# A change to a kernel

A Trainium2 kernel in Tile for eight cores. Each change is traced through the code before it is run; then its result is given, and at the end why.

## The inputs

From the reference program:

~~~python
kernel_name = 'mk_conv_preact_d1_conv_nhwc64_5c4015'
_drawn_inputs = setup_float32
def setup_float32(seed: int = 0):
    np.random.seed(seed)
    _w = jnp.asarray
    def _rec_inputs():
        import jax
        import jax.numpy as jnp
        _gk = jax.random.key(0)
        x = -0.0004039 + 1 * jax.random.normal(jax.random.fold_in(_gk, 1), (1, 512, 384, 64), jnp.float32)
        return x
    x = _rec_inputs()
    def _L0_conv_setup():
        import jax, jax.numpy as jnp
        import numpy as np
        INF = 1000000000.0
        EPS = 1e-05
        def layer_norm(x, g, b):
            mu = jnp.mean(x, axis=-1, keepdims=True)
            var = jnp.mean(jnp.square(x - mu), axis=-1, keepdims=True)
            return (x - mu) * jax.lax.rsqrt(var + EPS) * g + b
        key = jax.random.key(0)
        ks = jax.random.split(key, 12)
        B, S, N = (1, 512, 384)
        c_in, c_hid, c_z, H = (64, 32, 128, 8)
        d = c_hid * H
        sc = lambda fan: 1.0 / np.sqrt(fan)
        return {'m': jax.random.normal(ks[0], (B, S, N, c_in), jnp.float32), 'z': jax.random.normal(ks[1], (B, N, N, c_z), jnp.float32), 'mask': jnp.ones((B, N, N), jnp.float32), 'gamma_m': jnp.ones((c_in,), jnp.float32), 'beta_m': jnp.zeros((c_in,), jnp.float32), 'gamma_z': jnp.ones((c_z,), jnp.float32), 'beta_z': jnp.zeros((c_z,), jnp.float32), 'w_z': jax.random.normal(ks[2], (c_z, H), jnp.float32) * sc(c_z), 'b_z': jnp.zeros((H,), jnp.float32), 'w_v': jax.random.normal(ks[3], (c_in, d), jnp.float32) * sc(c_in), 'b_v': jnp.zeros((d,), jnp.float32), 'w_g': jax.random.normal(ks[4], (c_in, d), jnp.float32) * sc(c_in), 'b_g': jnp.zeros((d,), jnp.float32), 'w_o': jax.random.normal(ks[5], (d, c_in), jnp.float32) * sc(d), 'b_o': jnp.zeros((c_in,), jnp.float32)}
    _L0_conv_all = _L0_conv_setup()
    _L0_conv_in = {k: v for k, v in _L0_conv_all.items() if k in ('z', 'mask', 'gamma_m', 'beta_m', 'gamma_z', 'beta_z', 'w_z', 'b_z', 'w_v', 'b_v', 'w_g', 'b_g', 'w_o', 'b_o', )}
    del _L0_conv_all
    return {
        "x": x,
        "L0_conv_z": _L0_conv_in["z"],
        "L0_conv_mask": _L0_conv_in["mask"],
        "L0_conv_gamma_m": _L0_conv_in["gamma_m"],
        "L0_conv_beta_m": _L0_conv_in["beta_m"],
        "L0_conv_gamma_z": _L0_conv_in["gamma_z"],
        "L0_conv_beta_z": _L0_conv_in["beta_z"],
        "L0_conv_w_z": _L0_conv_in["w_z"],
        "L0_conv_b_z": _L0_conv_in["b_z"],
        "L0_conv_w_v": _L0_conv_in["w_v"],
        "L0_conv_b_v": _L0_conv_in["b_v"],
        "L0_conv_w_g": _L0_conv_in["w_g"],
        "L0_conv_b_g": _L0_conv_in["b_g"],
        "L0_conv_w_o": _L0_conv_in["w_o"],
        "L0_conv_b_o": _L0_conv_in["b_o"],
    }
def setup_float32(seed=0):
    import zlib
    import numpy as np
    out = dict(_drawn_inputs(seed))
    spreads = {'L0_conv_gamma_m': (1.0, 0.6),
     'L0_conv_beta_m': (0.0, 0.1),
     'L0_conv_gamma_z': (1.0, 0.6),
     'L0_conv_beta_z': (0.0, 2.0),
     'L0_conv_b_z': (0.0, 2.0),
     'L0_conv_b_v': (0.0, 0.1),
     'L0_conv_b_g': (0.0, 2.0),
     'L0_conv_b_o': (0.0, 0.1)}
    factors = {}
    for name, (base, spread) in spreads.items():
        noise = np.random.default_rng([zlib.crc32(name.encode()), seed]).standard_normal(out[name].shape)
        drawn = base * np.exp(spread * noise) if base else spread * noise
        out[name] = jnp.asarray(drawn.astype(out[name].dtype))
    for name, factor in factors.items():
        out[name] = (out[name] * factor).astype(out[name].dtype)
    return out
def setup_inputs():
    return {k: jnp.asarray(v).astype(jnp.bfloat16) for k, v in setup_float32(0).items()}
~~~

## The kernel

This version passes the check below. Lines that stand in the diff are not repeated here, as marked.

~~~python
from contextlib import ExitStack
import ml_dtypes
import numpy as np
from concourse import mybir
from concourse.libnrt import ArmIdentity
from concourse.replica_groups import get_dma_mask_from_physical
BF = mybir.dt.bfloat16
F32 = mybir.dt.float32
ET = mybir.EngineType
AF = mybir.ActivationFunctionType
OP = mybir.AluOpType
AX = mybir.AxisListType
S = 64
# ... lines 14 to 22 stand in the diff
    return {
        "x": (None, c, None, None),
        "L0_conv_z": (None, c, None, None),
        "L0_conv_mask": (None, c, None),
    }
def _arm_of_logical():
    return {a.logical: a for a in (ArmIdentity(k, n=128) for k in range(128))}
def kernel(tc, ins, outs):
    nc = tc.nc
    out = outs[0]
    x = ins["x"]
    z = ins["L0_conv_z"]
    mask = ins["L0_conv_mask"]
    arms = _arm_of_logical()
    P64 = np.eye(64) - 1.0 / 64
    P128 = np.eye(128) - 1.0 / 128
    idx = np.arange(128)
    grp = ((idx[:, None] % 64) // 2 == (idx[None, :] % 64) // 2) / 32.0
    pbd = np.kron(np.eye(2), P64)
    pdup = np.concatenate([np.concatenate([P64, P64], 1)] * 2, 0)
    cf = np.concatenate([P128, grp, pbd, pdup], 1).astype(np.float32)
    hot = np.zeros((128, 2, 32))
    for par in range(2):
        for uh in range(2):
            hot[64 * uh:64 * uh + 64, par, 2 * par + uh] = 1.0 / 64
    onesz = np.zeros((128, 4, 32))
    for s_ in range(4):
        onesz[:, s_, 8 * s_:8 * s_ + 8] = 1.0 / 128
    spread = np.zeros((128, 2, 2, 128))
    for hf in range(2):
        for mi2 in range(2):
            for uh in range(2):
                for par in range(2):
                    spread[64 * hf + 32 * mi2 + 2 * par + uh, mi2, uh, 64 * par:64 * par + 64] = 1.0
    sel = np.zeros((128, 3, 4, 4, 8))
    for g_ in range(3):
        for sub in range(4):
            for t_ in range(4):
                sel[16 * g_ + 4 * sub + t_, g_, t_, sub, :] = 1.0
    cb = np.concatenate([a.reshape(128, -1) for a in (hot, onesz, spread, sel)], 1).astype(ml_dtypes.bfloat16)
    cf_t = nc.inline_tensor(cf, name="tab_f32")
    cb_t = nc.inline_tensor(cb, name="tab_bf16")
    with ExitStack() as st:
        cp = st.enter_context(tc.sbuf_pool(name="consts", bufs=1))
# ... lines 67 to 76 stand in the diff
            return vp.tile([128, 3072], BF, tag="v", name=name)
        def col(name):
            return ins["L0_conv_" + name][:].rearrange("(p o) -> p o", o=1)
        nc.scalar.preload_act_table_set("natural_log_exp_and_others")
        identt = cp.tile([128, 128], BF, name="ident")
        nc.gpsimd.memset(identt[:], 0.0)
        nc.gpsimd.affine_select(out=identt[:], in_=identt[:], compare_op=OP.not_equal, fill=1.0, base=0,
                                pattern=[[-1, 128]], channel_multiplier=1)
        ident = identt[:]
        XC = 8
        xa = []
        for i in range(S // XC):
            t = big.tile([96, XC * 256], BF, tag=f"xa{i}", name="xa")
            nc.sync.dma_start(out=t[:].rearrange("p (s f) -> p s f", s=XC),
                              in_=x[0, i * XC:(i + 1) * XC].rearrange("s (p j) c -> p s (j c)", j=4))
            xa.append(t[:].rearrange("p (s j c) -> p s j c", s=XC, j=4))
        vecs = cp.tile([128, 9], BF, name="vecs")
        wz = cp.tile([128, 8], BF, name="wz")
        wvg = cp.tile([64, 512], BF, name="wvg")
        wo = cp.tile([128, 2, 64], BF, name="wo")
        bo = cp.tile([128, 64], BF, name="bo")
        mk = cp.tile([48, N], BF, name="mk")
        cfs = cp.tile([128, 512], F32, name="cfs")
        cbs = cp.tile([128, cb.shape[1]], BF, name="cbs")
        nc.sync.dma_start(out=wz[:], in_=ins["L0_conv_w_z"][:, :])
        nc.sync.dma_start(out=cfs[:], in_=cf_t[:, :])
        nc.sync.dma_start(out=cbs[:], in_=cb_t[:, :])
        nc.sync.dma_start(out=wvg[:, 0:256], in_=ins["L0_conv_w_v"][:, :])
        nc.sync.dma_start(out=wvg[:, 256:512], in_=ins["L0_conv_w_g"][:, :])
        nc.gpsimd.dma_start(out=vecs[:, 2:3], in_=col("gamma_z"))
        nc.gpsimd.dma_start(out=vecs[0:64, 0:1], in_=col("gamma_m"))
        nc.gpsimd.dma_start(out=vecs[0:64, 1:2], in_=col("beta_m"))
        nc.gpsimd.dma_start(out=vecs[:, 3:4], in_=col("beta_z"))
        nc.gpsimd.dma_start(out=vecs[:, 8:9], in_=ins["L0_conv_b_z"][:].rearrange("(o h e) -> o h e", o=1, e=1).to_broadcast([16, 8, 1]))
        nc.gpsimd.dma_start(out=vecs[:, 4:6], in_=ins["L0_conv_b_v"][:].rearrange("(g p) -> p g", g=2))
        nc.gpsimd.dma_start(out=vecs[:, 6:8], in_=ins["L0_conv_b_g"][:].rearrange("(g p) -> p g", g=2))
        p128 = cfs[:, 0:128]
        grpm = cfs[:, 128:256]
        pbdm = cfs[:, 256:384]
        pdupm = cfs[:, 384:512]
        hots = cbs[:, 0:64].rearrange("p (s m) -> p s m", s=2)
        onesz_s = cbs[:, 64:192].rearrange("p (s m) -> p s m", s=4)
# ... lines 119 to 140 stand in the diff
            for uu in range(4):
                for j in range(4):
                    for par in range(2):
                        o_ = (uu % 2) * 384 + j * 96
                        nc.tensor.transpose(pt[64 * par:64 * par + 64, uu // 2, o_:o_ + 96], xa[u4][:, 2 * uu + par, j, :], ident[0:96, 0:96])
            u0 = u4 * 4
            nc.scalar.copy(out=xT[:, u0:u0 + 2, :].rearrange("p u (n j) -> p u j n", j=4),
# ... lines 148 to 289 stand in the diff
                xc = bank2("xc")
                for uh in range(2):
                    for par in range(2):
                        nc.tensor.matmul(xc[64 * uh:64 * uh + 64, par, 0:N], w1[64 * par:64 * par + 64, :],
                                         xT[64 * par:64 * par + 64, 2 * m + uh, :], start=True, stop=True)
# ... lines 295 to 308 stand in the diff
            bc = bank2("bc")
            for uh in range(2):
# ... lines 311 to 354 stand in the diff
            s0 = sum(CHUNKS[:ch])
            for arm in tc.SwitchCoreId([ET.Pool, ET.SP], n=128):
                r = arm.logical % 8
                root = arms[arm.logical - r]
                if r != 0:
                    cc.remote_dma(stag[ch][r].rearrange("s p f -> p s f"), ost[:],
                                  remote_sem=cc.sems[2 + ch], pid=root.pa.pnc, routing_id=root.pa.rid,
                                  dma_engine_mask=get_dma_mask_from_physical(arm.pa.phys, root.pa.phys))
                else:
                    cc.wait_entry_barrier(synchronizes=[stag[ch][:]])
                    n = sum(get_dma_mask_from_physical(arms[arm.logical + k].pa.phys, arm.pa.phys).bit_count() for k in range(1, 8))
                    nc.sync.dma_start(out=out[0, s0:s0 + sc].rearrange("s (p j) c -> p s (j c)", p=128), in_=ost[:])
                    cc.wait_inc(cc.sems[2 + ch], n, acquire=[stag[ch][:]])
                    for k in range(1, 8):
# ... lines 369 to 411 stand in the diff
                    for hg in range(2):
                        nc.tensor.matmul(po[:, par * 192 + j * 64:par * 192 + j * 64 + 64],
                                         og[:, hg, par, :].rearrange("p (n j) -> p j n", j=3)[:, j, :],
# ... lines 415 to 426 stand in the diff
~~~

## The check

Each version is built for the chip and then run in the instruction-level simulator with its race detector on. The run must end, and the outputs must be finite and agree with the reference within bounds. A version can fail by a data race, a semaphore race, a deadlock, NaN or inf, wrong values, a read of memory that it has not written, or a refusal by the build. The simulator fills memory that was never written with NaN and refuses most reads of bytes that still belong to an earlier tile. Tile gives a tile its slot at its first write; tiles of one tag take their slots in the order in which the code first writes them, while other ready work may be reordered; a deadlock over slots is found when the kernel is built. The race detector takes semaphore waits and drains, with what follows from them, as order. Queue order serves between TensorE's matmuls and transposes, except in the row-tile case below; on another engine it does not order a compute instruction's write after an earlier compute instruction's read, whatever the distance. It also counts as data races, when nothing orders them, two engines on one PSUM bank and 32-partition quadrant, reads included; two matmuls from different row tiles of one tiling mode into one bank and quadrant; and two Pool instructions in which different Q7 cores both read or both write the same 16 partitions, the cores being counted from each operand's start partition. A wait on an engine's compute instruction covers its earlier compute instructions. Most reads of SBUF or PSUM bytes last written under another tensor's name are refused, padding included.

## Change 1, to the kernel above

~~~diff
--- before.py
+++ after.py
@@ -14,9 +14,9 @@
 N = 384
 NQ = 48
 H = 8
-CHUNKS = [8] * 7 + [4, 4]
-VBUFS = 9
-LOOKAHEAD = 8
+CHUNKS = [8] * 7 + [4, 2, 2]
+VBUFS = 7
+LOOKAHEAD = 4
 NOSYNC = mybir.DependencyInfo(mybir.DependencyClass.NoSync, mybir.DependencyReason.DATA)
 def input_shard_spec():
     c = ("core_a", "core_b", "hbm")
@@ -67,10 +67,14 @@
         big = st.enter_context(tc.sbuf_pool(name="big", bufs=1))
         vp = st.enter_context(tc.sbuf_pool(name="vp", bufs=VBUFS))
         lp = st.enter_context(tc.sbuf_pool(name="lp", bufs=2))
-        psA = st.enter_context(tc.psum_pool(name="psA", bufs=4))
         psB = st.enter_context(tc.psum_pool(name="psB", bufs=2))
+        ps0 = ExitStack()
+        psC = ps0.enter_context(tc.psum_pool(name="psC", bufs=3))
+        psM = ps0.enter_context(tc.psum_pool(name="psM", bufs=1))
         def bank(name, dt=F32, w=512):
-            return psA.tile([128, w], dt, tag="a1", name=name)
+            return psM.tile([128, w], dt, tag="m1", name=name)
+        def accbank(name):
+            return psC.tile([128, 512], F32, tag="acc", name=name)
         def bank2(name, dt=F32, w=512):
             return psB.tile([128, 2, w], dt, tag="b2", name=name)
         def vtile(name):
@@ -119,22 +123,24 @@
         spreads = cbs[:, 192:704].rearrange("p (a u m) -> p a u m", a=2, u=2)
         sels = cbs[:, 704:1088].rearrange("p (g m) -> p g m", g=3)
         stats_all = cp.tile([128, 8, 2], F32, name="stats_all")
-        w_all = big.tile([128, 8, 3, H, NQ], BF, name="w_all")
+        w_all = big.tile([128, 3, 8, 3, H, 16], BF, name="w_all")
         stag = [nc.dram_tensor(f"stag{i}", [8, sc, 128, 192], BF, kind="Internal") for i, sc in enumerate(CHUNKS)]
         cc = st.enter_context(tc.collective(
             replica_groups=[list(range(8))],
-            shared_outs=[stats_all[:], w_all[:]] + [t[:] for t in stag],
-            sems=2 + len(CHUNKS)))
+            shared_outs=[stats_all[:]] + [w_all[:, g_] for g_ in range(3)] + [t[:] for t in stag],
+            sems=4 + len(CHUNKS)))
         zts = [vtile("zt") for _ in range(6)]
         def zload(c8):
             nc.sync.dma_start(out=zts[c8][:].rearrange("p (q f) -> p q f", q=8),
                               in_=z[0, c8 * 8:c8 * 8 + 8].rearrange("q (p j) c -> p q (j c)", j=3))
-        for c8 in range(3):
+        nc.sync.dma_start(out=mk[:], in_=mask[0])
+        for c8 in range(6):
             zload(c8)
-        nc.sync.dma_start(out=mk[:], in_=mask[0])
+        st.enter_context(tc.manual_schedule(engines={ET.PE, ET.Activation, ET.DVE}))
         xT = big.tile([128, 32, N], BF, name="xT")
-        bst = cp.tile([128, 24, 6], F32, name="bst")
-        acc = cp.tile([128, 2, 8], F32, name="acc")
+        bst = cp.tile([128, 28, 6], F32, name="bst")
+        acc = cp.tile([128, 2, 4], F32, name="acc")
+        nbn = 0
         junk = cp.tile([128, N], BF, name="junk")
         for u4 in range(8):
             pt = bank2("xt", BF, 1024)
@@ -148,142 +154,97 @@
                            in_=pt[:, 0, 0:768].rearrange("p (u j n) -> p u j n", u=2, j=4))
             nc.scalar.copy(out=xT[:, u0 + 2, :].rearrange("p (n j) -> p j n", j=4),
                            in_=pt[:, 1, 0:384].rearrange("p (j n) -> p j n", j=4))
-            nc.scalar.activation(out=xT[:, u0 + 3, :].rearrange("p (n j) -> p j n", j=4),
-                                 in_=pt[:, 1, 384:768].rearrange("p (j n) -> p j n", j=4), func=AF.Copy, accum_out=acc[:, 0, u4:u4 + 1])
-            nc.scalar.activation(out=junk[:], in_=pt[:, 1, 384:768], func=AF.Square, accum_out=acc[:, 1, u4:u4 + 1])
-            for uu in range(3):
-                lastbn = nc.vector.bn_stats(out=bst[:, u4 * 3 + uu, :], in_=xT[:, u0 + uu, :])
+            dst = xT[:, u0 + 3, :].rearrange("p (n j) -> p j n", j=4)
+            src = pt[:, 1, 384:768].rearrange("p (j n) -> p j n", j=4)
+            if u4 % 2:
+                nc.scalar.activation(out=dst, in_=src, func=AF.Copy, accum_out=acc[:, 0, u4 // 2:u4 // 2 + 1])
+                nc.scalar.activation(out=junk[:], in_=pt[:, 1, 384:768], func=AF.Square, accum_out=acc[:, 1, u4 // 2:u4 // 2 + 1])
+            else:
+                nc.scalar.copy(out=dst, in_=src)
+            for uu in range(4 - u4 % 2):
+                nc.vector.bn_stats(out=bst[:, nbn, :], in_=xT[:, u0 + uu, :])
+                nbn += 1
         mv = cp.tile([128, 4], F32, name="mv")
         nc.vector.bn_aggr(out=mv[:, 0:2], in_=bst[:].rearrange("p a b -> p (a b)"))
         nc.vector.scalar_tensor_tensor(out=mv[:, 1:2], in0=mv[:, 0:1], scalar=mv[:, 0:1], in1=mv[:, 1:2], op0=OP.mult, op1=OP.add)
         nc.vector.tensor_reduce(out=mv[:, 2:4], in_=acc[:], axis=AX.X, op=OP.add)
         nc.vector.tensor_scalar(out=mv[:, 2:4], in0=mv[:, 2:4], scalar1=1.0 / (32 * N), scalar2=None, op0=OP.mult)
         mine = cp.tile([128, 2], F32, name="mine")
-        imine = nc.vector.scalar_tensor_tensor(out=mine[:], in0=mv[:, 0:2], scalar=0.75, in1=mv[:, 2:4], op0=OP.mult, op1=OP.add)
+        nc.vector.scalar_tensor_tensor(out=mine[:], in0=mv[:, 0:2], scalar=28.0 / 32, in1=mv[:, 2:4], op0=OP.mult, op1=OP.add)
         i1 = cc.remote_dma_broadcast_einops(stats_all[:], mine[:], remote_sem=cc.sems[0], repeat="R p f -> S p R f")
         cc.wait_inc(cc.sems[0], i1, acquire=[stats_all[:]])
-        for c8 in range(3, 6):
-            nc.gpsimd.tensor_copy(out=zts[c8][0:1, 0:1], in_=mine[0:1, 0:1])
-            zload(c8)
         nc.gpsimd.dma_start(out=wo[:], in_=ins["L0_conv_w_o"][:, :].rearrange("(g p) c -> p g c", g=2))
         nc.gpsimd.dma_start(out=bo[:], in_=ins["L0_conv_b_o"][:].rearrange("(o c) -> o c", o=1).to_broadcast([128, 64]))
-        setup = ExitStack()
-        setup.enter_context(tc.issue_after(imine.ins))
         eps = cp.tile([128, 1], F32, name="eps")
         nc.vector.memset(eps[:], 1e-5)
         vf = cp.tile([128, 9], F32, name="vf")
         gwz = cp.tile([128, 8], F32, name="gwz")
         nc.vector.tensor_copy(out=vf[:, 2:3], in_=vecs[:, 2:3])
         nc.vector.tensor_scalar(out=gwz[:], in0=wz[:], scalar1=vf[:, 2:3], scalar2=None, op0=OP.mult)
-        pwz = bank2("pwz")[:, 0, :]
+        pwz = bank("pwz")
         nc.tensor.matmul(pwz[:, 0:8], p128, gwz[:], start=True, stop=True)
         wzp = cp.tile([128, 4, 32], BF, name="wzp")
         nc.gpsimd.memset(wzp[:], 0.0)
         for s_ in range(4):
             nc.vector.tensor_copy(out=wzp[:, s_, 8 * s_:8 * s_ + 8], in_=pwz[:, 0:8])
-        lnexp = []
-        mt = cp.tile([128, 3, N], F32, name="mt")
-        wmine = cp.tile([128, 3, H, NQ], BF, name="wmine")
-        zst = ExitStack()
-        zp = zst.enter_context(tc.sbuf_pool(name="zp", bufs=2))
-        zs = zst.enter_context(tc.sbuf_pool(name="zs", bufs=1))
-        lgs = []
-        def zgroup(g_):
-            pl, pm, pe = bank("pl"), bank("pm"), bank("pe")
-            for c4 in range(4):
-                zt = zts[2 * g_ + c4 // 2][:].rearrange("p (q j c) -> p q j c", q=8, j=3)
-                pz = bank2("pz", BF, 1024)
-                for q_ in range(4):
-                    for j in range(3):
-                        o_ = (q_ % 2) * 384 + j * 128
-                        nc.tensor.transpose(pz[:, q_ // 2, o_:o_ + 128], zt[:, (c4 % 2) * 4 + q_, j, :], ident)
-                zT = zp.tile([128, 4, N], BF, name="zT")
-                sq = zp.tile([128, 4, N], BF, name="sqz")
-                nc.vector.tensor_copy(out=zT[:].rearrange("p (a b) n -> p a (b n)", a=2), in_=pz[:, :, 0:768])
-                if c4 == 1:
-                    nc.gpsimd.tensor_tensor(out=sq[:], in0=zT[:], in1=zT[:], op=OP.mult)
-                else:
-                    nc.scalar.activation(out=sq[:], in_=zT[:], func=AF.Square)
-                for (pp, lhs, rhs) in ((pl, wzp, zT), (pm, onesz_s, zT), (pe, onesz_s, sq)):
-                    for t_ in range(4):
-                        nc.tensor.matmul(pp[32 * t_:32 * t_ + 32, 0:N], lhs[:, c4, :], rhs[:, t_, :], start=(c4 == 0), stop=(c4 == 3))
-            m2 = zs.tile([128, N], F32, name="m2")
-            nc.scalar.activation(out=m2[:], in_=pm[:, 0:N], func=AF.Square)
-            va = zs.tile([128, N], F32, name="va")
-            nc.vector.tensor_tensor(out=va[:], in0=pe[:, 0:N], in1=m2[:], op=OP.subtract)
-            sdz = zs.tile([128, N], F32, name="sdz")
-            nc.scalar.activation(out=sdz[:], in_=va[:], func=AF.Ln, bias=eps[:])
-            rz = zs.tile([128, N], F32, name="rz")
-            nc.scalar.activation(out=rz[:], in_=sdz[:], func=AF.Exp, scale=-0.5)
-            lg = zs.tile([128, N], F32, name="lg")
-            lg2 = zs.tile([128, N], F32, tag=f"lg2{g_}", name="lg2")
-            nmx = zs.tile([128, 1], F32, tag=f"nmx{g_}", name="nmx")
-            nc.vector.tensor_tensor(out=lg[:], in0=pl[:, 0:N], in1=rz[:], op=OP.mult)
-            nc.vector.scalar_tensor_tensor(out=lg2[:], in0=lg[:], scalar=bz[:], in1=mt[:, g_, :], op0=OP.add, op1=OP.add)
-            nc.vector.tensor_reduce(out=nmx[:], in_=lg2[:], axis=AX.X, op=OP.max, negate=True)
-            ex = zs.tile([128, N], F32, name="ex")
-            sm = zs.tile([128, 1], F32, name="sm")
-            lnexp.append(nc.scalar.activation(out=ex[:], in_=lg2[:], func=AF.Exp, bias=nmx[:], accum_out=sm[:]))
-            rs = zs.tile([128, 1], F32, name="rs")
-            nc.vector.reciprocal(out=rs[:], in_=sm[:])
-            wn = zs.tile([128, N], BF, name="wn")
-            nc.vector.tensor_scalar(out=wn[:].rearrange("p (n j) -> p j n", j=3), in0=ex[:].rearrange("p (j n) -> p j n", j=3), scalar1=rs[:], scalar2=None, op0=OP.mult)
-            pw = bank2("pw", BF, 1024)[:, 0, :]
-            for kt in range(3):
-                nc.tensor.transpose(pw[:, kt * 128:kt * 128 + 128], wn[:, kt * 128:kt * 128 + 128], ident)
-            for kt in range(3):
-                nc.vector.tensor_copy(
-                    out=wmine[:, kt, :, g_ * 16:g_ * 16 + 16].rearrange("p h (s t) -> p t s h", t=4),
-                    in_=pw[:, kt * 128:kt * 128 + 128].rearrange("p (t s h) -> p t s h", t=4, s=4))
         wzr = cp.tile([128, 16, 8], BF, name="wzr")
         nc.gpsimd.tensor_copy(out=wzr[:], in_=wz[:].rearrange("p (o h) -> p o h", o=1).to_broadcast([128, 16, 8]))
-        pbz = bank2("pbz")[:, 0, :]
+        pbz = bank("pbz")
         nc.tensor.matmul(pbz[:, 0:1], wzr[:].rearrange("p t h -> p (t h)"), vecs[:, 3:4], start=True, stop=True)
         bz = cp.tile([128, 1], F32, name="bz")
         nc.vector.tensor_tensor(out=bz[:], in0=pbz[:, 0:1], in1=vecs[:, 8:9], op=OP.add)
-        for g_ in range(3):
-            pmk = bank2("pmk")[:, 0, :]
-            nc.tensor.matmul(pmk[:, 0:N], sels[0:48, g_, :], mk[:].rearrange("p (n j) -> p j n", j=3), start=True, stop=True)
-            nc.vector.tensor_scalar(out=mt[:, g_, :], in0=pmk[:, 0:N], scalar1=-1.0, scalar2=1e9, op0=OP.add, op1=OP.mult)
-        zgroup(0)
+        mt = cp.tile([128, 3, N], F32, name="mt")
         gwm = cp.tile([64, 512], F32, name="gwm")
-        nc.vector.tensor_copy(out=vf[0:64, 0:1], in_=vecs[0:64, 0:1])
-        nc.vector.tensor_scalar(out=gwm[:], in0=wvg[:], scalar1=vf[0:64, 0:1], scalar2=None, op0=OP.mult)
-        pwc = bank2("pwc")[:, 0, :]
-        nc.tensor.matmul(pwc[:, :], pdupm[0:64, :], gwm[:], start=True, stop=True)
         wc = cp.tile([128, 512], F32, name="wc")
-        nc.vector.tensor_copy(out=wc[:], in_=pwc[:])
-        pb0 = bank2("pb0")[:, 0, :]
-        for b_ in range(4):
-            nc.tensor.matmul(pb0[:, b_:b_ + 1], wvg[:, 128 * b_:128 * b_ + 128], vecs[0:64, 1:2], start=True, stop=True)
         b0 = cp.tile([128, 4], F32, name="b0")
-        nc.vector.tensor_tensor(out=b0[:], in0=pb0[:, 0:4], in1=vecs[:, 4:8], op=OP.add)
-        setup.close()
+        def setup2():
+            for g_ in range(3):
+                pmk = bank("pmk")
+                nc.tensor.matmul(pmk[:, 0:N], sels[0:48, g_, :], mk[:].rearrange("p (n j) -> p j n", j=3), start=True, stop=True)
+                nc.vector.tensor_scalar(out=mt[:, g_, :], in0=pmk[:, 0:N], scalar1=-1.0, scalar2=1e9, op0=OP.add, op1=OP.mult)
+                yield
+            nc.vector.tensor_copy(out=vf[0:64, 0:1], in_=vecs[0:64, 0:1])
+            nc.vector.tensor_scalar(out=gwm[:], in0=wvg[:], scalar1=vf[0:64, 0:1], scalar2=None, op0=OP.mult)
+            yield
+            pwc = bank("pwc")
+            nc.tensor.matmul(pwc[:, :], pdupm[0:64, :], gwm[:], start=True, stop=True)
+            nc.vector.tensor_copy(out=wc[:], in_=pwc[:])
+            yield
+            pb0 = bank("pb0")
+            for b_ in range(4):
+                nc.tensor.matmul(pb0[:, b_:b_ + 1], wvg[:, 128 * b_:128 * b_ + 128], vecs[0:64, 1:2], start=True, stop=True)
+            nc.vector.tensor_tensor(out=b0[:], in0=pb0[:, 0:4], in1=vecs[:, 4:8], op=OP.add)
+            yield
         ssum = cp.tile([128, 2], F32, name="ssum")
-        nc.vector.tensor_reduce(out=ssum[:], in_=stats_all[:].rearrange("p r f -> p f r"), axis=AX.X, op=OP.add)
-        pg = bank2("pg")[:, 0, :]
-        nc.tensor.matmul(pg[:, 0:2], grpm, ssum[:], start=True, stop=True)
         gst = cp.tile([128, 6], F32, name="gst")
-        nc.vector.tensor_copy(out=gst[:, 0:2], in_=pg[:, 0:2])
-        nc.vector.tensor_scalar(out=gst[:, 2:3], in0=gst[:, 0:1], scalar1=-1.0, scalar2=None, op0=OP.mult)
-        nc.vector.scalar_tensor_tensor(out=gst[:, 3:4], in0=gst[:, 2:3], scalar=gst[:, 0:1], in1=gst[:, 1:2], op0=OP.mult, op1=OP.add)
         gsd = cp.tile([128, 1], F32, name="gsd")
-        nc.scalar.activation(out=gsd[:], in_=gst[:, 3:4], func=AF.Ln, bias=eps[:])
-        nc.scalar.activation(out=gst[:, 4:5], in_=gsd[:], func=AF.Exp, scale=-0.5)
-        nc.vector.tensor_tensor(out=gst[:, 5:6], in0=gst[:, 2:3], in1=gst[:, 4:5], op=OP.mult)
+        w1 = cp.tile([128, 64], BF, name="w1")
+        bvec = cp.tile([128, 1], F32, name="bvec")
+        weff = cp.tile([128, 512], BF, name="weff")
         negm, rgn = gst[:, 2:3], gst[:, 4:5]
-        w1 = cp.tile([128, 64], BF, name="w1")
-        nc.vector.tensor_scalar(out=w1[:], in0=pdupm[:, 0:64], scalar1=rgn, scalar2=None, op0=OP.mult)
-        pbs = bank2("pbs")[:, 0, :]
-        nc.tensor.matmul(pbs[:, 0:1], pbdm, gst[:, 5:6], start=True, stop=True)
-        bvec = cp.tile([128, 1], F32, name="bvec")
-        nc.vector.tensor_copy(out=bvec[:], in_=pbs[:, 0:1])
-        weff = cp.tile([128, 512], BF, name="weff")
-        nc.vector.tensor_scalar(out=weff[:], in0=wc[:], scalar1=rgn, scalar2=None, op0=OP.mult)
+        def gnstat():
+            nc.vector.tensor_reduce(out=ssum[:], in_=stats_all[:].rearrange("p r f -> p f r"), axis=AX.X, op=OP.add)
+            pg = bank("pg")
+            nc.tensor.matmul(pg[:, 0:2], grpm, ssum[:], start=True, stop=True)
+            yield
+            nc.vector.tensor_copy(out=gst[:, 0:2], in_=pg[:, 0:2])
+            nc.vector.tensor_scalar(out=gst[:, 2:3], in0=gst[:, 0:1], scalar1=-1.0, scalar2=None, op0=OP.mult)
+            nc.vector.scalar_tensor_tensor(out=gst[:, 3:4], in0=gst[:, 2:3], scalar=gst[:, 0:1], in1=gst[:, 1:2], op0=OP.mult, op1=OP.add)
+            nc.scalar.activation(out=gsd[:], in_=gst[:, 3:4], func=AF.Ln, bias=eps[:])
+            yield
+            nc.scalar.activation(out=gst[:, 4:5], in_=gsd[:], func=AF.Exp, scale=-0.5)
+            nc.vector.tensor_tensor(out=gst[:, 5:6], in0=gst[:, 2:3], in1=gst[:, 4:5], op=OP.mult)
+            nc.vector.tensor_scalar(out=w1[:], in0=pdupm[:, 0:64], scalar1=rgn, scalar2=None, op0=OP.mult)
+            yield
+            pbs = bank("pbs")
+            nc.tensor.matmul(pbs[:, 0:1], pbdm, gst[:, 5:6], start=True, stop=True)
+            nc.vector.tensor_copy(out=bvec[:], in_=pbs[:, 0:1])
+            yield
+            nc.vector.tensor_scalar(out=weff[:], in0=wc[:], scalar1=rgn, scalar2=None, op0=OP.mult)
+            yield
         vq = {}
-        rstds = []
+        rstds = [lp.tile([128, N], BF, tag=f"rstd{mg}", bufs=1, name="rstd") for mg in range(4)]
         def lnvar(mg):
-            va = bank("va")
             sqs = []
             for mi in range(4):
                 m = 4 * mg + mi
@@ -295,14 +256,17 @@
                 sq = lp.tile([128, 2, N], BF, name="sq", bufs=8)
                 nc.scalar.activation(out=sq[:], in_=xc[:, :, 0:N], func=AF.Square, bias=bvec[:])
                 sqs.append(sq)
+                yield
+            va = bank("va")
             for par in range(2):
                 for mi in range(4):
                     nc.tensor.matmul(va[32 * mi:32 * mi + 32, 0:N], hots[:, par, :], sqs[mi][:, par, :], start=(par == 0), stop=(par == 1))
             lnv = lp.tile([128, N], F32, name="lnv")
+            yield
             nc.scalar.activation(out=lnv[:], in_=va[:, 0:N], func=AF.Ln, bias=eps[:])
-            rstd = lp.tile([128, N], BF, tag=f"rstd{mg}", bufs=1, name="rstd")
-            lnexp.append(nc.scalar.activation(out=rstd[:], in_=lnv[:], func=AF.Exp, scale=-0.5))
-            rstds.append(rstd)
+            yield
+            nc.scalar.activation(out=rstds[mg][:], in_=lnv[:], func=AF.Exp, scale=-0.5)
+            yield
         def lnmul(m):
             mg, mi = m // 4, m % 4
             hf = 64 * (mi // 2)
@@ -311,44 +275,149 @@
                 nc.tensor.matmul(bc[:, uh, 0:N], spreads[hf:hf + 64, mi % 2, uh, :], rstds[mg][hf:hf + 64, :], start=True, stop=True)
             xs = xT[:, 2 * m:2 * m + 2, :]
             nc.vector.scalar_tensor_tensor(out=xs, in0=xs, scalar=negm, in1=bc[:, :, 0:N], op0=OP.add, op1=OP.mult)
-        def v_proj(m):
-            lnmul(m)
-            vt = vtile("v")
-            v = vt[:].rearrange("p (b i d) -> p b i d", b=2, i=6)
-            for half in range(3):
-                pv = bank2("pv")
-                for a in range(2):
-                    i = half * 2 + a
-                    uh, kt = i // 3, i % 3
-                    for par in range(2):
-                        nc.tensor.matmul(pv[:, par, a * 256:a * 256 + 256],
-                                         xT[64 * par:64 * par + 64, 2 * m + uh, kt * 128:kt * 128 + 128],
-                                         weff[64 * par:64 * par + 64, 0:256], start=True, stop=True)
-                src = pv[:]
-                dst = v[:, :, half * 2:half * 2 + 2, :].rearrange("p b a d -> p b (a d)")
-                if half == 2 and m % 2 == 0:
-                    nc.vector.tensor_copy(out=dst, in_=src)
-                else:
-                    nc.scalar.copy(out=dst, in_=src)
-            vq[m] = v
-        zgroup(1)
-        zgroup(2)
+        def v_part(m, half, on_dve):
+            if half == 0:
+                vq[m] = vtile("v")[:].rearrange("p (b i d) -> p b i d", b=2, i=6)
+            v = vq[m]
+            pv = bank2("pv")
+            for a in range(2):
+                i = half * 2 + a
+                uh, kt = i // 3, i % 3
+                for par in range(2):
+                    nc.tensor.matmul(pv[:, par, a * 256:a * 256 + 256],
+                                     xT[64 * par:64 * par + 64, 2 * m + uh, kt * 128:kt * 128 + 128],
+                                     weff[64 * par:64 * par + 64, 0:256], start=True, stop=True)
+            dst = v[:, :, half * 2:half * 2 + 2, :].rearrange("p b a d -> p b (a d)")
+            if on_dve:
+                nc.vector.tensor_copy(out=dst, in_=pv[:])
+            else:
+                nc.scalar.copy(out=dst, in_=pv[:])
+        def vunits(m):
+            return [lambda: lnmul(m)] + [lambda h_=h_: v_part(m, h_, False) for h_ in range(3)]
+        wmine = [cp.tile([128, 3, H, 16], BF, name=f"wmine{g_}") for g_ in range(3)]
+        zst = ExitStack()
+        zp = zst.enter_context(tc.sbuf_pool(name="zp", bufs=3))
+        zs = zst.enter_context(tc.sbuf_pool(name="zs", bufs=2))
+        zTs, sqz, accs = {}, {}, {}
+        def ztrans(c):
+            zt = zts[c // 2][:].rearrange("p (q j c) -> p q j c", q=8, j=3)
+            pz = bank2("pz", BF, 1024)
+            for q_ in range(4):
+                for j in range(3):
+                    o_ = (q_ % 2) * 384 + j * 128
+                    nc.tensor.transpose(pz[:, q_ // 2, o_:o_ + 128], zt[:, (c % 2) * 4 + q_, j, :], ident)
+            zTs[c] = zp.tile([128, 4, N], BF, name="zT")
+            nc.vector.tensor_copy(out=zTs[c][:].rearrange("p (a b) n -> p a (b n)", a=2), in_=pz[:, :, 0:768])
+        def zsquare(c):
+            sqz[c] = zp.tile([128, 4, N], BF, name="sqz", bufs=4)
+            if c in (1, 4, 7):
+                nc.gpsimd.tensor_tensor(out=sqz[c][:], in0=zTs[c][:], in1=zTs[c][:], op=OP.mult)
+            else:
+                nc.scalar.activation(out=sqz[c][:], in_=zTs[c][:], func=AF.Square)
+        def zmm(which, c):
+            g_, c4 = c // 4, c % 4
+            if c4 == 0:
+                accs[which, g_] = accbank("z" + which)
+            lhs, rhs = {"l": (wzp, zTs), "m": (onesz_s, zTs), "e": (onesz_s, sqz)}[which]
+            for t_ in range(4):
+                nc.tensor.matmul(accs[which, g_][32 * t_:32 * t_ + 32, 0:N], lhs[:, c4, :], rhs[c][:, t_, :], start=(c4 == 0), stop=(c4 == 3))
+        lgt = {}
+        def soft_a(g_):
+            pl, pm, pe = accs["l", g_], accs["m", g_], accs["e", g_]
+            m2 = zs.tile([128, N], F32, name="m2")
+            nc.scalar.activation(out=m2[:], in_=pm[:, 0:N], func=AF.Square)
+            yield
+            va = zs.tile([128, N], F32, name="zva")
+            nc.vector.tensor_tensor(out=va[:], in0=pe[:, 0:N], in1=m2[:], op=OP.subtract)
+            yield
+            sdz = zs.tile([128, N], F32, tag="m2", name="sdz")
+            nc.scalar.activation(out=sdz[:], in_=va[:], func=AF.Ln, bias=eps[:])
+            yield
+            rz = zs.tile([128, N], F32, tag="zva", name="rz")
+            nc.scalar.activation(out=rz[:], in_=sdz[:], func=AF.Exp, scale=-0.5)
+            yield
+            lgt[g_] = zs.tile([128, N], F32, name="lg")
+            nc.vector.tensor_tensor(out=lgt[g_][:], in0=pl[:, 0:N], in1=rz[:], op=OP.mult)
+        def soft_b(g_):
+            lg2 = zs.tile([128, N], F32, name="lg2")
+            nmx = zs.tile([128, 1], F32, name="nmx")
+            nc.vector.scalar_tensor_tensor(out=lg2[:], in0=lgt[g_][:], scalar=bz[:], in1=mt[:, g_, :], op0=OP.add, op1=OP.add)
+            yield
+            nc.vector.tensor_reduce(out=nmx[:], in_=lg2[:], axis=AX.X, op=OP.max, negate=True)
+            yield
+            ex = zs.tile([128, N], F32, tag="lg", name="ex")
+            sm = zs.tile([128, 1], F32, name="sm")
+            nc.scalar.activation(out=ex[:], in_=lg2[:], func=AF.Exp, bias=nmx[:], accum_out=sm[:])
+            yield
+            rs = zs.tile([128, 1], F32, name="rs")
+            nc.vector.reciprocal(out=rs[:], in_=sm[:])
+            wn = zs.tile([128, N], BF, name="wn")
+            nc.vector.tensor_scalar(out=wn[:].rearrange("p (n j) -> p j n", j=3), in0=ex[:].rearrange("p (j n) -> p j n", j=3), scalar1=rs[:], scalar2=None, op0=OP.mult)
+            yield
+            pw = bank("pw", BF, 1024)
+            for kt in range(3):
+                nc.tensor.transpose(pw[:, kt * 128:kt * 128 + 128], wn[:, kt * 128:kt * 128 + 128], ident)
+            yield
+            for kt in range(3):
+                nc.vector.tensor_copy(
+                    out=wmine[g_][:, kt].rearrange("p h (s t) -> p t s h", t=4),
+                    in_=pw[:, kt * 128:kt * 128 + 128].rearrange("p (t s h) -> p t s h", t=4, s=4))
+            n_ = cc.remote_dma_broadcast_einops(
+                w_all[:, g_].rearrange("p r a b c -> p r (a b c)"), wmine[g_][:].rearrange("p a b c -> p (a b c)"),
+                remote_sem=cc.sems[1 + g_], repeat="R p f -> S p R f")
+            cc.wait_inc(cc.sems[1 + g_], n_, acquire=[w_all[:, g_]])
+            yield
+        threads = []
+        def tick():
+            for t_ in threads[:2]:
+                if next(t_, 0) == 0:
+                    threads.remove(t_)
+        def ln_thread():
+            yield from gnstat()
+            for mg in range(4):
+                yield from lnvar(mg)
+        threads.append(setup2())
+        ztrans(0)
+        zsquare(0)
+        ztrans(1)
+        zsquare(1)
+        lnt = ln_thread()
+        for c in range(12):
+            g_ = c // 4
+            if c == 7:
+                threads.append(lnt)
+            if c + 2 < 12:
+                ztrans(c + 2)
+                zsquare(c + 2)
+                tick()
+            zmm("l", c)
+            zmm("m", c)
+            tick()
+            if c > 0 and c % 4:
+                zmm("e", c - 1)
+            tick()
+            if c % 4 == 3:
+                zmm("e", c)
+                for _ in soft_a(g_):
+                    tick()
+                threads.insert(0, soft_b(g_))
+        while threads:
+            tick()
         zst.close()
-        i2 = cc.remote_dma_broadcast_einops(
-            w_all[:].rearrange("p r a b c -> p r (a b c)"), wmine[:].rearrange("p a b c -> p (a b c)"),
-            remote_sem=cc.sems[1], repeat="R p f -> S p R f")
-        cc.wait_inc(cc.sems[1], i2, acquire=[w_all[:]])
-        for mg in range(4):
-            lnvar(mg)
+        ps0.close()
         x2 = []
         for i in range(S // XC):
             t = big.tile([128, XC * 192], BF, tag=f"xa{i}", name="x2")
-            nc.gpsimd.tensor_copy(out=t[0:1, 0:1], in_=w_all[0:1, 0, 0, 0, 0:1])
+            nc.gpsimd.tensor_copy(out=t[0:1, 0:1], in_=w_all[0:1, 2, 0, 0, 0, 0:1])
             nc.sync.dma_start(out=t[:].rearrange("p (s f) -> p s f", s=XC),
                               in_=x[0, i * XC:(i + 1) * XC].rearrange("s (p j) c -> p s (j c)", j=3))
             x2.append(t[:].rearrange("p (s f) -> p s f", s=XC))
+        psA = st.enter_context(tc.psum_pool(name="psA", bufs=4))
+        def bank(name):
+            return psA.tile([128, 512], F32, tag="a1", name=name)
         for m in range(LOOKAHEAD):
-            v_proj(m)
+            for u_ in vunits(m):
+                u_()
         ap = st.enter_context(tc.sbuf_pool(name="ap", bufs=2))
         def send(ch, ost):
             sc = CHUNKS[ch]
@@ -369,43 +438,46 @@
                         nc.sync.dma_start(
                             out=out[0, k * S + s0:k * S + s0 + sc].rearrange("s q c -> (s q c)").rearrange("(a b) -> a b", a=128),
                             in_=stag[ch][k].rearrange("s p f -> (s p f)").rearrange("(a b) -> a b", a=128))
-        ch, left, ost, pending = 0, CHUNKS[0], None, []
-        for pr in range(32):
-            if pr % 2 == 0 and pr // 2 + LOOKAHEAD < 16:
-                v_proj(pr // 2 + LOOKAHEAD)
+        gts, ogs = {}, {}
+        state = {"ch": 0, "left": CHUNKS[0], "ost": None}
+        pending = []
+        def gate(pr, hg):
+            if pr >= 32:
+                return
+            if hg == 0:
+                gts[pr] = ap.tile([128, 2, 2, N], BF, name="g", bufs=3)
+            pgt = bank2("pgt")
+            for par in range(2):
+                nc.tensor.matmul(pgt[:, par, 0:N], weff[64 * par:64 * par + 64, 256 + 128 * hg:384 + 128 * hg],
+                                 xT[64 * par:64 * par + 64, pr, :], start=True, stop=True)
+            nc.scalar.activation(out=gts[pr][:, hg], in_=pgt[:, :, 0:N], func=AF.Sigmoid, bias=b0[:, 2 + hg:3 + hg])
+        def attend(pr, par, hg):
             m, uh = pr // 2, pr % 2
-            v = vq[m]
-            g = ap.tile([128, 2, 2, N], BF, name="g")
-            for hg in range(2):
-                pgt = bank2("pgt")
-                for par in range(2):
-                    nc.tensor.matmul(pgt[:, par, 0:N], weff[64 * par:64 * par + 64, 256 + 128 * hg:384 + 128 * hg],
-                                     xT[64 * par:64 * par + 64, pr, :], start=True, stop=True)
-                sig = nc.scalar.activation(out=g[:, hg], in_=pgt[:, :, 0:N], func=AF.Sigmoid, bias=b0[:, 2 + hg:3 + hg])
-                for prev in (lnexp if lnexp else [last]):
-                    tc.add_manual_dep(sig.ins, prev.ins.name, NOSYNC, reason="one activation table switch")
-                lnexp.clear()
-                last = sig
-            og = ap.tile([128, 2, 2, N], BF, name="og")
-            for par in range(2):
-                for hg in range(2):
-                    pa = bank("pa")
-                    for kt in range(3):
-                        for hl in range(4):
-                            h = hg * 4 + hl
-                            nc.tensor.matmul(pa[32 * hl:32 * hl + 32, 0:N].rearrange("p (r q) -> p r q", r=8),
-                                             v[:, par, uh * 3 + kt, 32 * h:32 * h + 32],
-                                             w_all[:, :, kt, h, :], start=(kt == 0), stop=(kt == 2))
-                    nc.vector.scalar_tensor_tensor(out=og[:, hg, par, :], in0=pa[:, 0:N], scalar=b0[:, hg:hg + 1],
-                                                   in1=g[:, hg, par, :], op0=OP.add, op1=OP.mult)
+            if par == 0 and hg == 0:
+                ogs[pr] = ap.tile([128, 2, 2, N], BF, name="og")
+            pa = bank("pa")
+            for kt in range(3):
+                for hl in range(4):
+                    h = hg * 4 + hl
+                    nc.tensor.matmul(pa[32 * hl:32 * hl + 32, 0:N].rearrange("p (g r q) -> p g r q", g=3, r=8),
+                                     vq[m][:, par, uh * 3 + kt, 32 * h:32 * h + 32],
+                                     w_all[:, :, :, kt, h, :], start=(kt == 0), stop=(kt == 2))
+            def nat(t):
+                return t.rearrange("p (r g q) -> p g r q", r=8, g=3)
+            nc.vector.scalar_tensor_tensor(out=nat(ogs[pr][:, hg, par, :]), in0=pa[:, 0:N].rearrange("p (g r q) -> p g r q", g=3, r=8),
+                                           scalar=b0[:, hg:hg + 1], in1=nat(gts[pr][:, hg, par, :]), op0=OP.add, op1=OP.mult)
+        def project(pr):
+            ch, left = state["ch"], state["left"]
             if left == CHUNKS[ch]:
-                ost = ap.tile([128, CHUNKS[ch], 192], BF, name="ost", bufs=3)
+                state["ost"] = ap.tile([128, CHUNKS[ch], 192], BF, name="ost", bufs=3)
+            ost = state["ost"]
             s_in = CHUNKS[ch] - left
             x2b = ap.tile([128, 2, 192], BF, name="x2b")
             s0 = 2 * pr
             nc.gpsimd.tensor_tensor(out=x2b[:].rearrange("p s (j c) -> p (s j) c", c=64),
                                     in0=x2[s0 // XC][:, s0 % XC:s0 % XC + 2, :].rearrange("p s (j c) -> p (s j) c", c=64),
                                     in1=bo[:].rearrange("p (o c) -> p o c", o=1).to_broadcast([128, 6, 64]), op=OP.add)
+            og = ogs.pop(pr)
             po = bank("po")
             for par in range(2):
                 for j in range(3):
@@ -415,12 +487,27 @@
                                          wo[:, hg, :], start=(hg == 0), stop=(hg == 1))
             nc.vector.tensor_tensor(out=ost[:, s_in:s_in + 2, :].rearrange("p s f -> p (s f)"), in0=po[:, 0:384],
                                     in1=x2b[:].rearrange("p s f -> p (s f)"), op=OP.add)
-            left -= 2
+            state["left"] = left - 2
             if pending:
                 send(*pending.pop())
-            if left == 0:
+            if state["left"] == 0:
                 pending.append((ch, ost))
-                ch += 1
-                left = CHUNKS[ch] if ch < len(CHUNKS) else 0
+                state["ch"] = ch + 1
+                state["left"] = CHUNKS[ch + 1] if ch + 1 < len(CHUNKS) else 0
+        gate(0, 0)
+        gate(0, 1)
+        extra = []
+        for pr in range(32):
+            if pr % 2 == 0 and pr // 2 + LOOKAHEAD < 16:
+                extra += vunits(pr // 2 + LOOKAHEAD)
+            for par in range(2):
+                gate(pr + 1, par)
+                if extra:
+                    extra.pop(0)()
+                attend(pr, par, 0)
+                attend(pr, par, 1)
+                if par == 0 and pr > 0:
+                    project(pr - 1)
+        project(31)
         for p_ in pending:
             send(*p_)
~~~

### Trace

1. The diff, hunk by hunk.
- Constants: `CHUNKS = [8] * 7 + [4, 2, 2]` (10 chunks, sum 64), `VBUFS = 7`, `LOOKAHEAD = 4`.
- Pools: `psA` is replaced by `psC` (3 banks) and `psM` (1 bank, tag m1) under `ps0`.
- Setup: `w_all` becomes `[128, 3, 8, 3, H, 16]`, `shared_outs` gets three slices of it, and `sems=4 + len(CHUNKS)`. All six z loads come early, and PE, Activation and DVE get manual order.
- Statistics: `bst` has 28 rows, `acc` 4 columns, weight 28/32.
- Body: generators `setup2`, `gnstat`, `lnvar`, `soft_b` are run by `tick()`. There are three broadcasts on `cc.sems[1 + g_]`. `psA` is opened again after `ps0.close()`.
- Main loop: split into `gate`, `attend`, `project`, with `extra` units.
- Not in any hunk: the body of `send` after `sc = CHUNKS[ch]`, old lines 355 to 368.

2. Statistics. `for uu in range(4 - u4 % 2)` gives 4 rows for even u4 and 3 for odd: 16 + 12 = 28, which fills `bst`. `acc[:, 0, u4 // 2...]` is written at u4 = 1, 3, 5, 7, so columns 0 to 3 are all written. The 28 equal-size rows weigh 28/32, and the rest is divided by 32·N. The values hold.

3. Does the single m1 bank deadlock? Three users keep it across a yield: pg, va and pw. The ticks by hand:
- `setup2` takes six yields in c = 0 and 1 and ends at the first tick of c = 2.
- `soft_b(0)` runs in c = 4 and 5 (transposes at the second tick of c = 5, copies at the third). It ends at the first tick of c = 6.
- At c = 7 `lnt` joins alone: pg matmul, pg copy, w1. During the four ticks of `soft_a(1)` come pbs, weff, and mi = 0 and 1.
- c = 8: `soft_b(1)` steps 1 to 3 beside mi 2, mi 3 and the va matmuls.
- c = 9, first tick: wn beside the Ln that reads va. Second tick: pw transposes beside Exp. So va's reader is emitted before pw's first write.
- c = 11 (two ticks, since c + 2 is 12): mi 3 and the va matmuls. `soft_a(2)` brings Ln, Exp, mi 0, mi 1.
- The tail repeats the c = 8 pattern: va at the third tick, Ln at the fourth, pw at the fifth, copies at the sixth.

Each holder's last reader precedes the next holder's first write in the code, so no cycle forms on m1.

4. The other slots.
- acc, 3 banks: zl, zm, ze of group 1 first appear at c = 4 and 5, after `soft_a(0)` has emitted its reads of all three.
- zT, 3 slots: `ztrans(c + 2)` follows `zmm("l", c - 1)` and `zmm("m", c - 1)`.
- sqz, 4 slots: c + 2 takes the slot of c − 2, whose `zmm("e", c - 2)` came at iteration c − 1, or at c − 2 when that is a group's end.
- b2: each tile is written and read within one step.
- zs: lg and ex alternate over two slots, and lg2 of a group has read lg before the slot returns.
- PSUM: psB takes 2 × 2 banks, psC 3, psM 1, total 8. `psA` takes 4 after the close.

5. The v tiles. Seven slots, six first held by `zts`; their last readers are the z transposes, long before `v_part`. In the loop two units are popped per pr, so four units (one m) per two pr. v[4] is finished at pr = 1 and used at pr = 8. At most about five v tiles live. `gate(pr + 1)` reads xT rows whose `lnmul` came earlier: m = 4 at pr = 0, needed by gate at pr = 7. `ogs` holds pr − 1 and pr; `project(pr - 1)` comes before the first write of pr + 1. These close.

6. Indices and operands. The matmul reads `w_all[:, :, :, kt, h, :]` as [3, 8, 16], which is 384 columns in one bank, in order g, r, q. `nat` places it at r·48 + g·16 + q, and `wmine[g_]` holds queries g·16 to g·16 + 15. The DVE operands have three free dimensions. The add takes one tensor from PSUM (`pa`), the other from SBUF. Chunks of 2 give `ost` [128, 2, 192], and 2·128·192 divides by 128. `x2` starts with a read of `w_all[0:1, 2, ...]`, acquired by the group 2 wait. Nothing illegal shows.

7. The semaphores. The broadcasts use `remote_sem=cc.sems[1 + g_]` and `cc.wait_inc(cc.sems[1 + g_], n_, acquire=[w_all[:, g_]])`: indices 1, 2 and 3. The pool now has 14, room for 0 to 3 plus ten chunks. What index does `send` take? The printed, unchanged lines say `remote_sem=cc.sems[2 + ch]` and `cc.wait_inc(cc.sems[2 + ch], n, acquire=[stag[ch][:]])`. With ch = 0 that is sems[2], with ch = 1 sems[3]. Chunk 9 uses 11, and 12 and 13 stay idle. Before the change the broadcast used only index 1, so 2 + ch was free. Now chunk 0 shares with w group 1, and chunk 1 with w group 2.

8. Does anything order the two sets of increments on the root core (logical rank 0)? The root's wait on sems[2] for group 1 is met by increments of the eight cores' broadcasts. A peer k emits `send(0, ost)` after its own attention, which needs `w_all` complete at k. That shows core j's group 1 data has landed at k, not at the root. The root's arrival comes from a separate destination of j's broadcast. The DMA page of the Trainium skill says completions on different engines are independent, and that two DMAs in flight sharing one semaphore let a wait pass before the earlier has fully landed. So k's chunk 0 increments can stand in for j's missing group 1 increments at the root.

9. Could the entry barrier close it? `cc.wait_entry_barrier(synchronizes=[stag[ch][:]])` stands in the root's branch only and names `stag`. It is emitted after the root's own waits on `w_all`. A peer's dependence on root data only shows that the root has sent group 2, which does not wait for the root's own receipt of group 1. So no printed line orders peer increments of chunk 0 after the root's wait for group 1. In real time chunk 0 comes much later, so values would likely be right, but the wait can be met by different increments, and that is what the race detector looks for.

10. Weighing. Slot order, PSUM, indices and statistics close. The fault left is the shared index: `cc.sems[2 + ch]` for ch 0 and 1 against `cc.sems[1 + g_]` for g_ 1 and 2. An early pass of that wait would also leave `w_all` or `stag` reads unordered, but the semaphore itself is met first. Whether the builder refuses the reuse is not shown. The forecast is a semaphore race on sems[2] at the root.

Verdict before the run: it fails with a semaphore race (chance of passing: 6 in 100).

### Result

The version was refused by the build.

~~~text
AssertionError: scalar_tensor_tensor: in1 lowers to [[1536, 128], [16, 3], [48, 8], [1, 16]], which has 3 free dimensions of more than one element; the compiler back end takes at most two besides the partition dimension (contiguous dimensions merge: slice or rearrange the operand so that they do, or issue one scalar_tensor_tensor per outer index) (the compiler back end: "ScalarTensorTensor instruction requires 2D or 3D inputs")
~~~

## Trying a fix

The message refuses `in1` of the `scalar_tensor_tensor` in `attend`: three free dimensions, two allowed. `nat(gts[pr][:, hg, par, :])` visits g, r, q with steps 16, 48, 1 and counts 3, 8, 16. Neither outer pair merges, since 8·48 is not 16 and 16·1 is not 48. `out=nat(ogs[...])` has the same shape; `pa` is contiguous. The change's g-major `w_all` brought in `nat`. A repair must give each operand at most two free dimensions and still store natural order for `project`; one instruction per g does so, and leaves matmul patterns alone. Other printed calls stay within two. Steps 7 to 9 hold a second fault: chunks 0 and 1 share sems 2 and 3 with the weight broadcasts, so both `2 + ch` become `4 + ch`.

~~~diff
--- before.py
+++ after.py
@@ -428,5 +428,5 @@
                 if r != 0:
                     cc.remote_dma(stag[ch][r].rearrange("s p f -> p s f"), ost[:],
-                                  remote_sem=cc.sems[2 + ch], pid=root.pa.pnc, routing_id=root.pa.rid,
+                                  remote_sem=cc.sems[4 + ch], pid=root.pa.pnc, routing_id=root.pa.rid,
                                   dma_engine_mask=get_dma_mask_from_physical(arm.pa.phys, root.pa.phys))
                 else:
@@ -434,5 +434,5 @@
                     n = sum(get_dma_mask_from_physical(arms[arm.logical + k].pa.phys, arm.pa.phys).bit_count() for k in range(1, 8))
                     nc.sync.dma_start(out=out[0, s0:s0 + sc].rearrange("s (p j) c -> p s (j c)", p=128), in_=ost[:])
-                    cc.wait_inc(cc.sems[2 + ch], n, acquire=[stag[ch][:]])
+                    cc.wait_inc(cc.sems[4 + ch], n, acquire=[stag[ch][:]])
                     for k in range(1, 8):
                         nc.sync.dma_start(
@@ -465,6 +465,7 @@
             def nat(t):
                 return t.rearrange("p (r g q) -> p g r q", r=8, g=3)
-            nc.vector.scalar_tensor_tensor(out=nat(ogs[pr][:, hg, par, :]), in0=pa[:, 0:N].rearrange("p (g r q) -> p g r q", g=3, r=8),
-                                           scalar=b0[:, hg:hg + 1], in1=nat(gts[pr][:, hg, par, :]), op0=OP.add, op1=OP.mult)
+            for g_ in range(3):
+                nc.vector.scalar_tensor_tensor(out=nat(ogs[pr][:, hg, par, :])[:, g_], in0=pa[:, 128 * g_:128 * g_ + 128].rearrange("p (r q) -> p r q", r=8),
+                                               scalar=b0[:, hg:hg + 1], in1=nat(gts[pr][:, hg, par, :])[:, g_], op0=OP.add, op1=OP.mult)
         def project(pr):
             ch, left = state["ch"], state["left"]
~~~

Each call now covers 8 runs of 16 elements, two free dimensions for `out` and `in1`, and the three calls fill all 384 columns of `og` once. Chunks use semaphores 4 to 13, exactly the 14 declared, and none is shared with indices 0 to 3. The build stopped early, so a slot deadlock or a race in the new manual order could still show; the trace's slot count makes that less likely than a pass. Chance of passing: 75 in 100.

The patched version passed the check.

The run confirms that the three hunks together pass; the patched version was not run on a chip. The split cures the refusal by issuing three `scalar_tensor_tensor` calls in place of one. Reordering the matmul's views could be another place to mend. No run had the split without the two semaphore hunks, so that race is not proven. "Other printed calls stay within two" holds for `scalar_tensor_tensor` only: the `wmine[g_]` `tensor_copy` has three.

## Why change 1 failed

The deciding rule comes from the message: `scalar_tensor_tensor` takes at most two free dimensions of more than one element besides the partition dimension, counted after contiguous ones merge. Before the change the add in `attend`'s place read and wrote plain rows of 384, `g[:, hg, par, :]` and `og[:, hg, par, :]`, because `w_all` kept its 48 queries per core together. The shared semaphore index is a separate hazard, which the refused build does not reach.

On a chip. The build refuses this version, so no program exists and nothing reaches a chip.

The trace in hindsight. Step 6 went wrong. It quoted `nat`, computed r·48 + g·16 + q, counted "three free dimensions" and closed with "Nothing illegal shows", without asking how many dimensions this instruction takes or whether g, r, q merge. They do merge in `pa`, which has one free dimension, and not in the two `nat` views. Step 10 went wrong with it: it counts the indices as closed, calls the shared index the only fault left and forecasts a semaphore race, where the build refused the add. Every printed `scalar_tensor_tensor` of the kernel before the change has at most two free dimensions, as in `xs` with `bc[:, :, 0:N]`. That is a hint; the limit itself is stated only by the message. Step 3 has a slip that does not change its outcome: at c = 11, c + 2 is 13; it is 12 at c = 10, and both iterations have two ticks.

Steps 7 to 9 found the shared index: `cc.sems[2 + ch]` meets `cc.sems[1 + g_]` for ch 0 and 1. The patched version removes it with `cc.sems[4 + ch]`, indices 4 to 13 of 14. No run had the legal add together with the shared index, so its outcome as a race is untested. Those steps also treat `cc.wait_inc` as a wait that stands at its place in the code; by default it only declares a count, which later accesses of the `acquire` buffers wait for. A build refusal comes before any race in any case.

To carry over. When a change gives `scalar_tensor_tensor` a new view, write out each operand's step and count pairs, drop dimensions of one element, merge what is contiguous, and check that at most two free dimensions remain.
